# A change to a kernel

A Trainium2 kernel in raw Bass. Each change is traced through the code before it is run; then its result is given, and at the end why.

## The inputs

From the reference program:

~~~python
kernel_name = 'mk_gnn_resnorm_d4_gnn_r16_126f6d'
~~~

The reference program's inputs, by name, type and shape:

~~~text
x: float32 [6250, 128]
src: int32 [100000]
dst: int32 [100000]
L0_gnn_Wq: float32 [128, 128]
L0_gnn_Wk: float32 [128, 128]
L0_gnn_Wv: float32 [128, 128]
L0_gnn_Wo: float32 [128, 128]
L0_gnn_bo: float32 [128]
L0_gnn_W1: float32 [256, 128]
L0_gnn_b1: float32 [256]
L0_gnn_W2: float32 [128, 256]
L0_gnn_b2: float32 [128]
L0_gnn_bn1_w: float32 [128]
L0_gnn_bn1_b: float32 [128]
L0_gnn_bn2_w: float32 [128]
L0_gnn_bn2_b: float32 [128]
L1_gnn_Wq: float32 [128, 128]
L1_gnn_bq: float32 [128]
L1_gnn_Wk: float32 [128, 128]
L1_gnn_bk: float32 [128]
L1_gnn_Wv: float32 [128, 128]
L1_gnn_bv: float32 [128]
L1_gnn_Wskip: float32 [128, 128]
L1_gnn_bskip: float32 [128]
L1_gnn_Wbeta: float32 [384, 1]
L2_gnn_W1: float32 [128, 100]
L2_gnn_b1: float32 [100]
L2_gnn_W2: float32 [100, 100]
L2_gnn_b2: float32 [100]
L2_gnn_W3: float32 [100, 100]
L2_gnn_b3: float32 [100]
L2_gnn_W4: float32 [100, 128]
L2_gnn_b4: float32 [128]
L3_gnn_W1a: float32 [128, 256]
L3_gnn_b1a: float32 [256]
L3_gnn_W1b: float32 [256, 256]
L3_gnn_b1b: float32 [256]
L3_gnn_W2a: float32 [256, 256]
L3_gnn_b2a: float32 [256]
L3_gnn_W2b: float32 [256, 128]
L3_gnn_b2b: float32 [128]
~~~

## The kernel

This version passes the check below. Parts that the changes do not touch are left out, as marked.

~~~python
from contextlib import ExitStack
import concourse.bass as bass
from concourse import mybir
P = 128
NODES, EDGES, D = 6250, 100000, 128
BLOCKS = -(-NODES // P)
LAST = NODES - (BLOCKS - 1) * P
TILES = -(-EDGES // P)
GB = 7
GROUPS = BLOCKS // GB
GN = GB * P
HALF = 4
UNROLL = 2 * HALF
TURNS = -(-(TILES + BLOCKS - 1) // UNROLL)
# ... lines 15 to 21 left out
H1, C1 = 4, D // 4
HID = 100
A0 = D + H0 + 1
A1 = D + H1
# ... lines 26 to 32 left out
AX = mybir.AxisListType
ds = bass.ds
# ... lines 35 to 37 left out
WIDE = BLOCKS * WIN
# ... lines 39 to 53 left out
class Memory:
    def __init__(self, nc, ctx):
        def sb(name, n, dt=F32):
            return ctx.enter_context(nc.sbuf_tensor(name, [P, n], dt))
# ... lines 58 to 62 left out
        self.used = 0
# ... lines 64 to 70 left out
        self.sums = big
        self.gin_sums = big[:, BLOCKS * A0:]
        self.q = big[:, BLOCKS * A0:]
        self.score = big[:, 0:SC]
# ... lines 75 to 77 left out
        self.weight = big[:, 9000:9000 + SC]
        self.x_scratch = split(self.q[:, 5000:5000 + ROWS * (P + 1)], ROWS, P + 1)
        self.feat = take(BLOCKS * P)
        rows = take(UNROLL * 2 * D)
        self.rows = split(rows, UNROLL, 2 * D)
        self.hit = split(take(UNROLL * P), 2, HALF, P)
        self.hitT = split(take(UNROLL * P), 2, HALF, P)
        self.prod = take(HALF * D)
        self.msg = split(take(2 * HALF * A0), 2, HALF, A0)
# ... lines 87 to 92 left out
        self.src = take(COLS, I32)
        self.idx = take(UNROLL, I32)
        self.block = take(COLS, I32)
# ... lines 96 to 98 left out
        self.ring4 = split(take(4 * HALF * 2 * D), 4 * HALF, 2 * D)
        self.idx4 = take(4 * HALF, I32)
        self.hit4 = split(take(4 * HALF * P), 4, HALF, P)
        self.used = 0
# ... lines 103 to 122 left out
        self.used = 0
# ... lines 124 to 135 left out
        self.w, at = {}, 0
# ... lines 137 to 140 left out
        self.column, at = {}, 0
# ... lines 142 to 145 left out
        self.spread, at = {}, 0
# ... lines 147 to 161 left out
        self.gathered = [ctx.enter_context(nc.semaphore(f"gathered{k}")) for k in range(UNROLL)]
        self.gathered_before = 0
        self.stored_before = 0
        self.gathered4 = [ctx.enter_context(nc.semaphore(f"gathered4_{r}")) for r in range(4)]
        self.gathered4_before = 0
        self.pool_stored = [ctx.enter_context(nc.semaphore("pool_stored"))]
        self.ps = ctx.enter_context(nc.psum_tensor("ps", [P, 8 * 512], F32))
    def bank(self, k, n=512):
        return self.ps[:, 512 * k:512 * k + n]
class Where:
    def __init__(self, block, flag):
        self.block, self.flag = block, flag
# ... lines 174 to 199 left out
            def _(sp):
                for s in sems:
                    sp.sem_clear(s)
        self.block = self.ctx.enter_context(nc.Block())
# ... lines 204 to 208 left out
def copies(ap, axis, n):
    ap = ap.unsqueeze(axis)
    shape = list(ap.shape)
    shape[axis] = n
    return ap.broadcast_to(shape)
def group_rows(table, g):
    return table[ds(g * GN, GN), :].rearrange("(b p) f -> p b f", p=P)
def load_blocks(engine, regs, m, first):
    engine.load(regs, m.block[0:1, ds(first, HALF)])
    return [engine.snap(r, min_val=0, max_val=BLOCKS - 1) for r in regs]
def wait(engine, sem, n):
    if not (isinstance(n, int) and n <= 0):
        engine.wait_ge(sem, n)
def registers(nc, engine, name, n=HALF):
    return [engine.alloc_register(f"{name}{k}") for k in range(n)]
def plan(nc, m, t, again=False):
    with Phase(nc, "plan2" if again else "plan", "rows_in params_in made conv ranked compared counted stepped based "
# ... lines 226 to 258 left out
        def _(pool):
            pool.iota(ints[:, 0:COLS], [[1, COLS]], base=0, channel_multiplier=0).then_inc(made, 1)
            pool.iota(ints[:, COLS:COLS + ROWS], [[P, ROWS]], base=0, channel_multiplier=1).then_inc(made, 1)
            pool.memset(m.ones[:, :], 1.0).then_inc(made, 1)
        @block.vector
        def _(dve):
# ... lines 265 to 289 left out
            for j in range(ROWS):
                c = slice(j * P, (j + 1) * P)
                dve.tensor_scalar(m.pick0[:, c], tile_of[:, c], m.tile_id[:, j:j + 1], None, ALU.is_equal).then_inc(picked, 1)
                before = max(j - 1, 0)
# ... lines 294 to 296 left out
            dve.tensor_scalar(block_of, block_of, -float(P), None, ALU.mult).then_inc(based, 1)
            dve.tensor_tensor(m.rows.rearrange("p a b -> p (a b)")[:, 0:COLS], ramp, tile_of, ALU.subtract).then_inc(based, 1)
# ... lines 299 to 302 left out
            for j in range(ROWS):
                c = slice(j * P, (j + 1) * P)
                dve.tensor_tensor(m.local[:, c], m.ps[:, 1024 + j * P:1024 + (j + 1) * P], block_of[:, c], ALU.add).then_inc(done, 1)
                dve.tensor_copy(m.src[:, c], m.ps[:, 2048 + j * P:2048 + (j + 1) * P]).then_inc(done, 1)
        @block.tensor
        def _(pe):
# ... lines 309 to 314 left out
            for j in range(ROWS):
                pe.wait_ge(picked, 2 * (j + 1))
                c = slice(j * P, (j + 1) * P)
                for at, rows in ((1024, m.dst_rows[:, :]), (2048, src_f)):
                    out = m.ps[:, at + j * P:at + (j + 1) * P]
                    mm = pe.matmul(out, rows[:, c], m.pick0[:, c], start=True, stop=(j == 0))
                    if j:
                        mm = pe.matmul(out, rows[:, (j - 1) * P:j * P], m.pick1[:, c], start=False, stop=True)
                    mm.then_inc(drawn, 1)
def gathers(pool, m, table, f, idx_copied, issued, free, gathered):
    with pool.Fori(0, TURNS) as i:
        for h in range(2):
            pool.wait_ge(free, 2 * i + h + 1)
            pool.tensor_copy(m.idx[:, h * HALF:(h + 1) * HALF],
                             m.src[:, ds(i * UNROLL + h * HALF, HALF)]).then_inc(idx_copied, 1)
            pool.wait_ge(idx_copied, 2 * i + h + 1)
            pool.sem_inc(issued, 1)
            for k in range(h * HALF, (h + 1) * HALF):
                pool.indirect_dma_start(m.rows[:, k, 0:f], None, table,
                                        bass.IndirectOffsetOnAxis(m.idx[:, k:k + 1], 0)).then_inc(gathered[k], 16)
def gathers4(pool, m, table, f, idx_copied, issued, free, gathered):
# ... lines 336 to 348 stand in the diff
def hits(dve, m, h, first):
    return dve.tensor_tensor(m.hit[:, h], copies(m.number[:, :], 1, HALF),
                             copies(m.local[:, ds(first, HALF)], 2, P), ALU.is_equal)
def sum_rows(nc, m, tag, table, f, sums, width):
    with Phase(nc, tag, "idx_copied issued free used added hit_ready", m.gathered) as (
            block, idx_copied, issued, free, used, added, hit_ready, *gathered):
        before = m.gathered_before
        m.gathered_before += 16 * TURNS
        @block.gpsimd
        def _(pool):
            gathers(pool, m, table, f, idx_copied, issued, free, gathered)
        @block.tensor
        def _(pe):
            pe.sem_inc(free, 2)
            with pe.Fori(0, TURNS) as i:
                for h in range(2):
                    pe.wait_ge(hit_ready, 2 * i + h + 1)
                    for k in range(HALF):
                        slot = h * HALF + k
                        pe.wait_ge(gathered[slot], before + 16 * i + 16)
                        pe.wait_ge(added, i * UNROLL + slot + 1)
                        pe.matmul(m.bank(slot, f), m.hit[:, h, k, :], m.rows[:, slot, 0:f],
                                  start=True, stop=True).then_inc(used, 1)
                    pe.wait_ge(used, i * UNROLL + (h + 1) * HALF)
                    pe.sem_inc(free, 1)
        @block.vector
        def _(dve):
            regs = registers(nc, dve, tag)
            dve.sem_inc(added, UNROLL)
            with dve.Fori(0, TURNS) as i:
                for h in range(2):
                    hits(dve, m, h, i * UNROLL + h * HALF).then_inc(hit_ready, 1)
                for h in range(2):
                    at = load_blocks(dve, regs, m, i * UNROLL + h * HALF)
                    for k in range(HALF):
                        slot = h * HALF + k
                        to = sums[:, ds(at[k] * width, f)]
                        dve.wait_ge(used, i * UNROLL + slot + 1)
                        dve.wait_ge(added, UNROLL + i * UNROLL + slot)
                        dve.tensor_tensor(to, to, m.bank(slot, f), ALU.add).then_inc(added, 1)
def attend(nc, m, table):
    with Phase(nc, "at0", "idx_copied issued free used added hit_ready turned copied q_ready multiplied "
# ... lines 391 to 393 left out
        before = m.gathered4_before
# ... lines 395 to 397 left out
        def _(pool):
            gathers4(pool, m, table, 2 * D, idx_copied, issued, free, gathered)
        @block.tensor
        def _(pe):
            regs = registers(nc, pe, "at0pe")
            pe.sem_inc(free, 4)
            def products(j, r):
# ... lines 405 to 409 left out
                pe.wait_ge(used, (j + 2) * HALF)
                pe.sem_inc(free, 1)
            def turn(j, r):
                pe.wait_ge(hit_ready, j + 1)
                wait(pe, copied, j - 1)
# ... lines 415 to 417 left out
            def queries(j, h):
                at = load_blocks(pe, regs, m, j * HALF)
                pe.wait_ge(copied, j + 1)
                wait(pe, multiplied, j - 1)
                for k in range(HALF):
                    mm = pe.matmul(m.bank(6 + h)[:, k * P:(k + 1) * P], m.hitT[:, h, k, :],
                                   m.q[:, ds(at[k] * D, D)], start=True, stop=True)
                mm.then_inc(q_ready, 1)
            def half(j, r):
                turn(j + 2, (r + 2) % 4)
                products(j, r)
                queries(j + 2, r % 2)
            pe.sem_inc(used, HALF)
            turn(0, 0)
            turn(1, 1)
            queries(0, 0)
            queries(1, 1)
            for j in range(4):
                half(j, j)
            with pe.Fori(1, TURNS // 2) as i:
                for r in range(4):
                    half(4 * i + r, r)
        @block.scalar
        def _(act):
            def copy(j, h):
                act.wait_ge(turned, j + 1)
                wait(act, q_ready, j - 1)
                act.activation(m.hitT[:, h], m.bank(4 + h).rearrange("p (k n) -> p k n", k=HALF), ACT.Copy).then_inc(copied, 1)
            def exps(j, h):
                act.wait_ge(clipped, j + 1)
# ... lines 448 to 462 stand in the diff
            dve.memset(m.msg[:, :, :, D + H0:A0], 1.0).then_inc(ones_in, 1)
            dve.wait_ge(ones_in, 1)
            dve.sem_inc(added, HALF)
            def half(i, j, h, r, first=False):
                if not first:
                    at = load_blocks(dve, regs, m, (j - 1) * HALF)
                def add(k):
                    if first:
                        return
                    to = m.sums[:, ds(at[k] * A0, A0)]
                    dve.wait_ge(used, j * HALF + k + 1)
                    dve.wait_ge(added, j * HALF + k)
                    dve.tensor_tensor(to, to, m.bank(k, A0), ALU.add).then_inc(added, 1)
                rows = m.ring4[:, r * HALF:(r + 1) * HALF, :]
                dve.wait_ge(q_ready, j + 1)
                dve.wait_ge(gathered[r], before + 64 * i + 64)
                prod = m.prod[:, :].rearrange("p (k n) -> p k n", k=HALF)
                dve.tensor_tensor(prod, rows[:, :, 0:D],
                                  m.bank(6 + h).rearrange("p (k n) -> p k n", k=HALF), ALU.mult).then_inc(multiplied, 1)
                add(0)
                dve.wait_ge(multiplied, j + 1)
                dve.tensor_reduce(raw[:, h], m.prod[:, :].rearrange("p (n c) -> p n c", c=C0), AX.X, ALU.add).then_inc(reduced, 1)
                add(1)
                dve.wait_ge(reduced, j + 1)
# ... lines 487 to 489 left out
                wait(dve, used, j * HALF)
                hits4(dve, m, (r + 2) % 4, (j + 2) * HALF).then_inc(hit_ready, 1)
                add(3)
                dve.wait_ge(weights_ready, j + 1)
                dve.tensor_tensor(m.msg[:, h, :, 0:D].rearrange("p k (n c) -> p k n c", c=C0),
                                  rows[:, :, D:2 * D].rearrange("p k (n c) -> p k n c", c=C0),
                                  copies(m.msg[:, h, :, D:D + H0], 3, C0), ALU.mult).then_inc(weighted, 1)
            hits4(dve, m, 0, 0).then_inc(hit_ready, 1)
            hits4(dve, m, 1, HALF).then_inc(hit_ready, 1)
            half(0, 0, 0, 0, True)
            for j in range(1, 4):
                half(0, j, j % 2, j)
            with dve.Fori(1, TURNS // 2) as i:
                for r in range(4):
                    half(i, 4 * i + r, r % 2, r)
            at = load_blocks(dve, regs, m, (2 * TURNS - 1) * HALF)
            for k in range(HALF):
                to = m.sums[:, ds(at[k] * A0, A0)]
# ... lines 508 to 602 stand in the diff
            with act.Fori(0, TURNS) as i:
                for h in range(2):
                    act.wait_ge(added, i * UNROLL + (h + 1) * HALF)
                    act.activation(m.msg[:, h, :, D:A1],
                                   m.weight[:, ds((i * UNROLL + h * HALF) * H1, HALF * H1)].rearrange("p (k n) -> p k n", n=H1),
                                   ACT.Copy).then_inc(weights_ready, 1)
        @block.vector
# ... lines 610 to 641 stand in the diff
        turned_scores = m.stage_c[:, 0:H1 * P]
        turned_picks = m.stage_a[:, 0:2 * P]
        @block.tensor
        def _(pe):
            for j in range(ROWS):
                c = slice(j * P, (j + 1) * P)
                if j:
                    pe.wait_ge(copied, 2 * j)
                for h in range(H1):
# ... lines 651 to 653 left out
                pe.wait_ge(copied, 2 * (j + 1))
# ... lines 655 to 662 left out
        def _(act):
            for j in range(ROWS):
                act.wait_ge(turned, j + 1)
                if j:
                    act.wait_ge(placed, 2 * j - 1)
                act.activation(turned_scores, m.bank(0), ACT.Copy).then_inc(copied, 1)
                act.activation(turned_picks, m.bank(1, 2 * P), ACT.Copy).then_inc(copied, 1)
        @block.vector
        def _(dve):
            for j in range(ROWS):
                dve.wait_ge(placed, min(2 * (j + 2) - 1, 2 * ROWS - 1))
                dve.tensor_copy(m.srow[:, j], m.bank(2 + j % 2).rearrange("p (h e) -> p h e", h=H1)).then_inc(taken, 1)
# ... lines 675 to 752 left out
        def _(act):
            for j in range(ROWS):
                act.wait_ge(maxed, ROWS + j + 1)
                act.activation(m.srow[:, j], m.srow[:, j], ACT.Exp, scale=float(C1) ** -0.5).then_inc(exped, 1)
# ... lines 757 to 782 left out
def turn_blocks(pe, m, bank, of, rows=P):
# ... lines 784 to 813 left out
def project0(nc, m, t, table):
    with Phase(nc, "pr0", "loaded projected dve_out act_out stage_free zeroed", m.pool_stored) as (
            block, loaded, projected, dve_out, act_out, stage_free, zeroed, stored):
        before = m.stored_before
# ... lines 818 to 820 left out
        def _(sp):
            with sp.Fori(0, GROUPS) as g:
                sp.wait_ge(projected, g * GB + GB)
                sp.dma_start(m.stage_a[:, :], t["xT"][:, ds(g * GN, GN)]).then_inc(loaded, 16)
        @block.tensor
        def _(pe):
            pe.sem_inc(projected, GB)
            with pe.Fori(0, GROUPS) as g:
                pe.wait_ge(loaded, g * 16 + 16)
                for b in range(GB):
                    pe.wait_ge((dve_out, act_out)[b % 2], g * share[b % 2] + b // 2 + 1)
                    pe.matmul(m.bank(b, 3 * D), m.stage_a[:, b * P:(b + 1) * P], m.w["wqkv0"][:, 0, :],
                              start=True, stop=True).then_inc(projected, 1)
# ... lines 834 to 845 left out
        def _(act):
            act.sem_inc(act_out, share[1])
            with act.Fori(0, GROUPS) as g:
                act.wait_ge(stage_free, g + 1)
                for b in range(1, GB, 2):
                    act.wait_ge(projected, g * GB + GB + b + 1)
                    act.activation(m.q[:, ds((g * GB + b) * D, D)], m.bank(b)[:, 0:D], ACT.Copy)
                    act.activation(m.stage_c[:, b * 2 * D:(b + 1) * 2 * D], m.bank(b)[:, D:3 * D], ACT.Copy).then_inc(act_out, 1)
        @block.gpsimd
        def _(pool):
            pool.sem_inc(stage_free, 1)
            with pool.Fori(0, GROUPS) as g:
                pool.wait_ge(dve_out, (g + 2) * share[0])
                pool.wait_ge(act_out, (g + 2) * share[1])
                pool.dma_start(group_rows(table, g), blocks(m.stage_c[:, :], 2 * D)).then_inc(stored, 16)
                pool.wait_ge(stored, before + g * 16 + 16)
                pool.sem_inc(stage_free, 1)
# ... lines 863 to 880 left out
def attend_out(nc, m, t):
    with Phase(nc, "ao0", "loaded inv scaled_in turned copied out done degs rooted2 stats rooted scaled") as (
# ... lines 883 to 886 left out
        def _(sp):
            with sp.Fori(0, GROUPS) as g:
                sp.wait_ge(done, g + 1)
                sp.dma_start(m.stage_c[:, 0:GN], t["xT"][:, ds(g * GN, GN)]).then_inc(loaded, 16)
# ... lines 891 to 912 left out
        def _(pe):
            with pe.Fori(0, GROUPS) as g:
                pe.wait_ge(scaled_in, g + 1)
                turn_blocks(pe, m, 0, m.stage_a).then_inc(turned, 1)
                pe.wait_ge(copied, g + 1)
                feature_product(pe, m, 2, [(m.w["wo"][:, 0, :], m.stage_b)]).then_inc(out, 1)
        @block.scalar
        def _(act):
            with act.Fori(0, GROUPS) as g:
                act.wait_ge(turned, g + 1)
                act.activation(m.stage_b[:, :], m.ps[:, 0:GN], ACT.Copy).then_inc(copied, 1)
            act.wait_ge(degs, 1)
            act.activation(m.norm[:, :], deg, ACT.Sqrt).then_inc(rooted2, 1)
            batch_root(act, m, stats, rooted)
def feed_forward(nc, m):
    with Phase(nc, "ff0", "normed hidden relu0 relu1 out done stats rooted scaled") as (
# ... lines 929 to 931 left out
        def _(act):
            act.sem_inc(done, 1)
            with act.Fori(0, GROUPS) as g:
                act.wait_ge(done, g + 1)
                act.activation(m.stage_a[:, :], m.feat[:, ds(g * GN, GN)], ACT.Identity,
                               bias=m.shift, scale=m.scale).then_inc(normed, 1)
                act.wait_ge(hidden, g * 2 + 1)
                act.activation(act0, m.ps[:, 0:GN], ACT.Relu, bias=m.column["b1"][:, 0:1]).then_inc(relu0, 1)
            batch_root(act, m, stats, rooted)
        @block.tensor
        def _(pe):
            with pe.Fori(0, GROUPS) as g:
                pe.wait_ge(normed, g + 1)
                for o in range(2):
                    feature_product(pe, m, 2 * o, [(m.w["w1"][:, 0, o * P:(o + 1) * P], m.stage_a)]).then_inc(hidden, 1)
                pe.wait_ge(relu0, g + 1)
                pe.wait_ge(relu1, g + 1)
                feature_product(pe, m, 4, [(m.w["w2"][:, 0, :], act0), (m.w["w2"][:, 1, :], act1)]).then_inc(out, 1)
        @block.vector
        def _(dve):
            with dve.Fori(0, GROUPS) as g:
                dve.wait_ge(hidden, g * 2 + 2)
                dve.tensor_scalar(act1, m.ps[:, 1024:1024 + GN], m.column["b1"][:, 1:2], 0.0, ALU.add, ALU.max).then_inc(relu1, 1)
                dve.wait_ge(out, g + 1)
                dve.scalar_tensor_tensor(m.feat[:, ds(g * GN, GN)], m.ps[:, 2048:2048 + GN], m.column["b2"],
# ... lines 957 to 969 stand in the diff
            act.sem_inc(done, 1)
            with act.Fori(0, GROUPS) as g:
                act.wait_ge(done, g + 1)
                act.activation(m.stage_a[:, :], m.feat[:, ds(g * GN, GN)], ACT.Identity,
                               bias=m.shift, scale=m.scale).then_inc(normed, 1)
                take_roots(act, m, root, stats, rooted, g)
                act.wait_ge(lned, g * GB + GB)
                act.activation(m.x[:, ds(g * GN, GN)], m.stage_b[:, :], ACT.Copy).then_inc(xed, 1)
                act.wait_ge(turned2, g + 1)
                act.activation(m.stage_a[:, :], m.ps[:, 1024:1024 + GN], ACT.Copy).then_inc(copied2, 1)
# ... lines 980 to 982 left out
                act.sem_inc(done, 1)
        @block.tensor
        def _(pe):
            pe.sem_inc(evened, 4)
# ... lines 987 to 998 left out
        def _(dve):
            with dve.Fori(0, GROUPS) as g:
                dve.wait_ge(turned, g + 1)
                dve.tensor_tensor(m.stage_b[:, :], m.ps[:, 0:GN], m.x[:, ds(g * GN, GN)], ALU.add).then_inc(added, 1)
                dve.wait_ge(added, g + 1)
# ... lines 1004 to 1008 left out
                    at = (g * GB + b) * D
                    dve.tensor_tensor(m.q[:, ds(at, D)], ps[:, 0:D], bias[:, 0:D], ALU.add).then_inc(evac, 1)
                    dve.tensor_tensor(m.stage_c[:, b * 2 * D:(b + 1) * 2 * D], ps[:, D:3 * D], bias[:, D:3 * D],
                                      ALU.add).then_inc(evac, 1)
                    dve.tensor_tensor(m.feat[:, ds(at, D)], ps[:, 3 * D:4 * D], bias[:, 3 * D:4 * D], ALU.add).then_inc(evac, 1)
        @block.gpsimd
        def _(pool):
# ... lines 1016 to 1024 stand in the diff
            block, vec, gate, stats, summing, rooted, inverted, lned, turned, copied, xed, projected, placed, stored, done):
        root = m.small[:, 330:330 + GB]
        z = blocks(m.small[:, 200:200 + GB * H1], H1)
        logit, beta = m.small[:, 340:340 + GB], m.small[:, 350:350 + GB]
        wbeta = m.spread["wbeta"]
        steps = 11
        @block.vector
        def _(dve):
            dve.tensor_tensor(m.prod[:, 0:D], wbeta[:, 0:D], wbeta[:, 2 * D:3 * D], ALU.add).then_inc(vec, 1)
            dve.tensor_tensor(m.prod[:, D:2 * D], wbeta[:, D:2 * D], wbeta[:, 2 * D:3 * D], ALU.subtract).then_inc(vec, 1)
            dve.sem_inc(done, 1)
            with dve.Fori(0, GROUPS) as g:
                s = blocks(m.sums[:, ds(g * (GB * A1), GB * A1)], A1)
# ... lines 1038 to 1042 left out
                dve.tensor_scalar(z, s[:, :, D:A1], 1e-16, None, ALU.max).then_inc(vec, 1)
# ... lines 1044 to 1046 left out
                dve.tensor_tensor(blocks(a).rearrange("p b (n c) -> p b n c", c=C1),
                                  s[:, :, 0:D].rearrange("p b (n c) -> p b n c", c=C1), copies(z, 3, C1), ALU.mult).then_inc(vec, 1)
                dve.tensor_tensor(blocks(b), blocks(skip), copies(m.prod[:, D:2 * D], 1, GB), ALU.mult).then_inc(vec, 1)
                after(4)
                dve.tensor_tensor(blocks(c), blocks(a), copies(m.prod[:, 0:D], 1, GB), ALU.mult).then_inc(vec, 1)
# ... lines 1052 to 1054 left out
                dve.tensor_reduce(logit, blocks(b), AX.X, ALU.add).then_inc(vec, 1)
# ... lines 1056 to 1059 left out
                dve.tensor_tensor(blocks(c), blocks(c), copies(beta, 2, P), ALU.mult).then_inc(vec, 1)
# ... lines 1061 to 1088 left out
def plan_windows(nc, m, t, x_table):
    with Phase(nc, "pw", "rows_in made vec compared counted picked drawn kept") as (
# ... lines 1091 to 1100 left out
        def _(sp):
            for to, name in ((dst_i, "dst"), (src_i, "src")):
                sp.dma_start(to.rearrange("p (j e) -> p j e", e=P),
                             t[name].rearrange("(j p) e -> p j e", p=P)).then_inc(rows_in, 16)
            sp.dma_start(x_table.rearrange("(b p) f -> p b f", p=P), blocks(m.x[:, :])).then_inc(kept, 16)
            sp.wait_ge(rows_in, 32)
            sp.wait_ge(kept, 16)
        @block.gpsimd
        def _(pool):
            pool.iota(m.wint, [[1, WCOLS]], base=0, channel_multiplier=0).then_inc(made, 1)
            pool.memset(m.zeros, 0.0).then_inc(made, 1)
            pool.memset(m.slots, 0.0).then_inc(made, 1)
# ... lines 1113 to 1181 left out
        def _(pe):
# ... lines 1183 to 1187 left out
            for j in range(ROWS):
                pe.wait_ge(picked, j + 1)
                for k in range(8):
                    rows = (dst_f, src_f)[k // 4]
# ... lines 1192 to 1197 left out
def count_edges(nc, m, adj):
    with Phase(nc, "ce", "hot product moved added cleaned stored0 stored1 stored2 stored3") as (
            block, hot, product, moved, added, cleaned, *stored):
        bank = lambda h, k: m.bank(h * HALF + k, WIDE)
        @block.vector
        def _(dve):
            regs = registers(nc, dve, "cedve", UNROLL)
# ... lines 1205 to 1208 left out
            def half(j, h, at, first=False):
                if not first or j:
                    dve.wait_ge(product, j * HALF)
                for k in range(HALF):
# ... lines 1213 to 1220 left out
                    to = m.slots[:, ds(at[k], WIDE)]
# ... lines 1222 to 1246 left out
        def _(act):
            regs = registers(nc, act, "ceact", 4 * HALF)
            def half(j, h, at=None, whole=None, seen=None):
# ... lines 1250 to 1272 left out
        def _(sp):
            regs = [sp.alloc_register(f"cesp{k}") for k in range(3 * HALF)]
            def half(j, r, first=False):
# ... lines 1276 to 1278 left out
                for k in range(HALF):
                    slot, to_block, to_part = (sp.snap(v, min_val=0, max_val=most) for v, most in
# ... lines 1281 to 1297 left out
def first_parts(nc, m, table):
    with Phase(nc, "fp", "rows_in vec") as (block, rows_in, vec):
        rows = blocks(m.parts[1].bitcast(F32)[:, 0:BLOCKS * HID], HID)
        parts = m.parts[0][:, 0:BLOCKS * 3 * HID].rearrange("p (b t f) -> p b t f", t=3, f=HID)
        @block.sync
        def _(sp):
            sp.dma_start(rows, table.rearrange("(b p) f -> p b f", p=P)).then_inc(rows_in, 16)
            sp.wait_ge(rows_in, 16)
# ... lines 1306 to 1315 left out
def dense(nc, m, tag, adj, kind, f, source, fn=None, target=None, weights=(), biases=(), check=False, out=None):
# ... lines 1317 to 1324 left out
    with Phase(nc, tag, "loaded0 loaded1 loaded2 multiplied checked summed scaled turned copied hidden relued projected vec "
# ... lines 1326 to 1339 left out
        def _(sp):
            def load(b, k, i):
                wait(sp, multiplied, b - 2)
                if check:
                    wait(sp, checked, b - 2)
                rows = adj[b * P:(b + 1) * P, :] if isinstance(b, int) else adj[ds(b * P, P), :]
                sp.dma_start(m.adj[k], rows).then_inc(loaded[k], 16)
                if kind == "gin_end":
                    store(b - 3)
# ... lines 1349 to 1425 left out
        def _(dve):
            def finish(b, k, i):
# ... lines 1428 to 1450 left out
                if kind == "gcn":
                    dve.wait_ge(projected, b + 1)
                    then(dve.tensor_scalar(m.h[:, 0:fn], out_bank[:, 0:fn], here, None, ALU.mult))
                    rows = m.h[:, 0:fn]
# ... lines 1455 to 1458 left out
                if gin:
                    dve.wait_ge(projected, b + 1)
                    then(dve.tensor_tensor(m.h[:, 0:fn], out_bank[:, 0:fn], biases[1], ALU.add))
                    rows = m.h[:, 0:fn]
# ... lines 1463 to 1466 left out
                if end:
# ... lines 1468 to 1478 left out
                    rows = x
                if target is not None:
                    fo = D if end else fn
                    ho = -(-fo // D)
                    to = m.parts[target][:, ds(b * (3 * fo), 3 * fo)].rearrange("p (h t f) -> p h t f", h=ho, t=3)
# ... lines 1484 to 1498 left out
    def _(sp):
        with sp.Fori(0, GROUPS) as g:
            sp.wait_ge(placed, g + 1)
            if xed is not None:
                sp.wait_ge(xed, g + 1)
            sp.sem_inc(done, 1)
            sp.dma_start(group_rows(table, g), blocks(m.sums[:, ds(g * GN, GN)])[:, :, 0:f]).then_inc(stored, 16)
        sp.wait_ge(stored, 16 * GROUPS)
# ... lines 1507 to 1532 left out
        def _(act):
            with act.Fori(0, GROUPS) as g:
                act.wait_ge(turned, g + 1)
                act.activation(m.stage_b[0:HID, :], m.ps[0:HID, 0:GN], ACT.Relu, bias=bias[0:HID, :]).then_inc(relued, 1)
# ... lines 1537 to 1560 left out
        def _(act):
            with act.Fori(0, GROUPS) as g:
                take_roots(act, m, root, stats, rooted, g)
                act.wait_ge(lned, g * GB + GB)
                act.activation(m.x[:, ds(g * GN, GN)], m.stage_b[:, :], ACT.Copy).then_inc(xed, 1)
        @block.sync
        def _(sp):
            with sp.Fori(0, GROUPS) as g:
                sp.wait_ge(placed, g + 1)
                sp.wait_ge(xed, g + 1)
                sp.sem_inc(done, 1)
                sp.dma_start(group_rows(table, g), blocks(m.gin_sums[:, ds(g * GN, GN)])).then_inc(stored, 16)
            sp.wait_ge(stored, 16 * GROUPS)
# ... lines 1574 to 1616 left out
        def _(sp):
            with sp.Fori(0, GROUPS) as g:
                sp.wait_ge(placed, g + 1)
                sp.sem_inc(done, 1)
                sp.dma_start(group_rows(table, g), blocks(m.sums[:, ds(g * 2 * GN, 2 * GN)], 2 * D)).then_inc(stored, 16)
            sp.wait_ge(stored, 16 * GROUPS)
def gin_bank(m, b, n):
    return m.bank(6 + b % 2, n)
def gin_end(nc, m, out):
    with Phase(nc, "gf3", "staged turned copied0 copied1 hidden relu0 relu1 projected vec stats summing rooted inverted lned stored done") as (
# ... lines 1627 to 1663 left out
        def _(dve):
            a, b = m.stage_a[:, :], m.stage_b[:, :]
            with dve.Fori(0, GROUPS) as g:
# ... lines 1667 to 1671 left out
                dve.tensor_tensor(blocks(a), blocks(m.ps[:, 0:GN]), copies(m.spread["b2b"], 1, GB), ALU.add).then_inc(vec, 1)
# ... lines 1673 to 1677 left out
        def _(sp):
            with sp.Fori(0, GROUPS - 1) as g:
                sp.wait_ge(lned, g * GB + GB)
                sp.dma_start(group_rows(out, g), blocks(m.stage_c[:, 0:GN])).then_inc(stored, 16)
                sp.wait_ge(stored, g * 16 + 16)
                sp.sem_inc(done, 1)
            sp.wait_ge(lned, GROUPS * GB)
            first = (GROUPS - 1) * GN
            whole = (GB - 1) * P
            sp.dma_start(out[first:first + whole, :].rearrange("(b p) f -> p b f", p=P),
                         blocks(m.stage_c[:, 0:whole])).then_inc(stored, 16)
            sp.dma_start(out[first + whole:NODES, :], m.stage_c[0:LAST, whole:whole + P]).then_inc(stored, 16)
            sp.wait_ge(stored, 16 * (GROUPS + 1))
def restore(nc, m, x, sums):
    with Phase(nc, "re", "loaded") as (block, loaded):
        @block.sync
        def _(sp):
            sp.dma_start(blocks(m.x[:, :]), x.rearrange("(b p) f -> p b f", p=P)).then_inc(loaded, 16)
            sp.dma_start(blocks(m.sums[:, 0:BLOCKS * P])[:, :, 0:HID],
                         sums.rearrange("(b p) f -> p b f", p=P)).then_inc(loaded, 16)
            sp.wait_ge(loaded, 32)
def clear_sums(nc, m, n):
    with Phase(nc, "cs", "zeroed") as (block, zeroed):
        @block.vector
        def _(dve):
# ... lines 1703 to 1709 stand in the diff
        plan(nc, m, t)
        project0(nc, m, t, tables["kv"])
# ... lines 1712 to 1723 stand in the diff
        first_parts(nc, m, tables["h1"])
        layer = lambda c, w: dict(fn=w.shape[2], weights=[w], biases=[c])
        dense(nc, m, "d1", adj, "gcn", HID, 0, target=1, **layer(m.column["c1"], m.w["g2"]))
        dense(nc, m, "d2", adj, "gcn", HID, 1, target=0, **layer(m.column["c2"], m.w["g3"]))
        dense(nc, m, "d3", adj, "gcn", HID, 0, target=1, **layer(m.column["c3"], m.w["g4"]))
        dense(nc, m, "d4", adj, "gcn_end", D, 1, target=0, biases=[m.spread["c4"]])
        dense(nc, m, "d5", adj, "gin", D, 0, fn=2 * D, target=1, weights=[m.w["w1a"], m.w["w1b"]],
              biases=[m.column["b1a"], m.spread["b1b"]])
        dense(nc, m, "d6", adj, "gin_end", 2 * D, 1, fn=D, weights=[m.w["w2a"], m.w["w2b"]],
              biases=[m.column["b2a"], m.spread["b2b"]], check=True, out=out)
        Phase.flag = m.flag
        plan(nc, m, t, again=True)
        restore(nc, m, tables["x1"], tables["h1"])
        sum_rows(nc, m, "s1", tables["h1"], HID, m.sums, D)
        gcn_step(nc, m, "n1", m.w["g2"], m.column["c1"], HID, tables["h2"])
        sum_rows(nc, m, "s2", tables["h2"], HID, m.sums, D)
        gcn_step(nc, m, "n2", m.w["g3"], m.column["c2"], HID, tables["h3"])
        sum_rows(nc, m, "s3", tables["h3"], HID, m.sums, D)
        gcn_step(nc, m, "n3", m.w["g4"], m.column["c3"], D, tables["h4"])
        sum_rows(nc, m, "s4", tables["h4"], D, m.sums, D)
        gcn_end(nc, m, tables["x"])
        sum_rows(nc, m, "s5", tables["x"], D, m.gin_sums, D)
        gin_step(nc, m, tables["g"])
        sum_rows(nc, m, "s6", tables["g"], 2 * D, m.sums, 2 * D)
        gin_end(nc, m, out)
        Phase.flag = None
# ... lines 1750 to 1785 left out
~~~

## The check

Each version is built for the chip and then run in the instruction-level simulator with its race detector on. The run must end, and the outputs must be finite and agree with the reference within bounds. A version can fail by a data race, a semaphore race, a deadlock, NaN or inf, wrong values, a read of memory that it has not written, or a refusal by the build. The simulator fills memory that was never written with NaN and refuses most reads of bytes that still belong to an earlier tile. The race detector takes semaphore waits and drains, with what follows from them, as order. Queue order serves between TensorE's matmuls and transposes, except in the row-tile case below; on another engine it does not order a compute instruction's write after an earlier compute instruction's read, whatever the distance. It also counts as data races, when nothing orders them, two engines on one PSUM bank and 32-partition quadrant, reads included; two matmuls from different row tiles of one tiling mode into one bank and quadrant; and two Pool instructions in which different Q7 cores both read or both write the same 16 partitions, the cores being counted from each operand's start partition. A wait on an engine's compute instruction covers its earlier compute instructions. Most reads of SBUF or PSUM bytes last written under another tensor's name are refused, padding included.

## Change 1, to the kernel above

~~~diff
--- before.py
+++ after.py
@@ -336,13 +336,14 @@
     with pool.Fori(0, TURNS // 2) as i:
         for r in range(4):
             pool.wait_ge(free, 4 * i + r + 1)
-            pool.tensor_copy(m.idx4[:, r * HALF:(r + 1) * HALF],
-                             m.src[:, ds(i * (4 * HALF) + r * HALF, HALF)]).then_inc(idx_copied, 1)
             pool.wait_ge(idx_copied, 4 * i + r + 1)
             pool.sem_inc(issued, 1)
             for k in range(HALF):
                 pool.indirect_dma_start(m.ring4[:, r * HALF + k, 0:f], None, table,
                                         bass.IndirectOffsetOnAxis(m.idx4[:, r * HALF + k:r * HALF + k + 1], 0)).then_inc(gathered[r], 16)
+def copy_indices(act, m, j, r, issued, idx_copied):
+    wait(act, issued, j - 2)
+    act.activation(m.idx4[:, r * HALF:(r + 1) * HALF], m.src[:, ds(j * HALF, HALF)], ACT.Copy).then_inc(idx_copied, 1)
 def hits4(dve, m, r, first):
     return dve.tensor_tensor(m.hit4[:, r], copies(m.number[:, :], 1, HALF),
                              copies(m.local[:, ds(first, HALF)], 2, P), ALU.is_equal)
@@ -448,15 +449,21 @@
                 wait(act, used, j * HALF)
                 act.activation(m.msg[:, h, :, D:D + H0], raw[:, h].rearrange("p (k n) -> p k n", k=HALF),
                                ACT.Exp, scale=float(C0) ** -0.5).then_inc(weights_ready, 1)
+            copy_indices(act, m, 0, 0, issued, idx_copied)
+            copy_indices(act, m, 1, 1, issued, idx_copied)
+            copy_indices(act, m, 2, 2, issued, idx_copied)
             copy(0, 0)
             copy(1, 1)
-            for j in range(2):
-                exps(j, j)
-                copy(j + 2, j)
-            with act.Fori(1, TURNS) as i:
-                for h in range(2):
-                    exps(2 * i + h, h)
-                    copy(2 * i + h + 2, h)
+            copy_indices(act, m, 3, 3, issued, idx_copied)
+            for j in range(4):
+                exps(j, j % 2)
+                copy(j + 2, j % 2)
+                copy_indices(act, m, j + 4, j, issued, idx_copied)
+            with act.Fori(1, TURNS // 2) as i:
+                for r in range(4):
+                    exps(4 * i + r, r % 2)
+                    copy(4 * i + r + 2, r % 2)
+                    copy_indices(act, m, 4 * i + r + 4, r, issued, idx_copied)
         @block.vector
         def _(dve):
             regs = registers(nc, dve, "at0dve")
@@ -508,95 +515,128 @@
                 dve.wait_ge(used, 2 * TURNS * HALF + k + 1)
                 dve.wait_ge(added, 2 * TURNS * HALF + k)
                 dve.tensor_tensor(to, to, m.bank(k, A0), ALU.add).then_inc(added, 1)
-def score(nc, m, table):
-    with Phase(nc, "sc1", "idx_copied issued free hit_ready turned copied q_ready multiplied reduced", m.gathered) as (
-            block, idx_copied, issued, free, hit_ready, turned, copied, q_ready, multiplied, reduced, *gathered):
-        before = m.gathered_before
-        m.gathered_before += 16 * TURNS
+def score(nc, m, table, edge_values):
+    with Phase(nc, "sc1", "idx_copied issued free hit_ready turned copied q_ready multiplied reduced "
+               "kept0 kept1 kept2 kept3", m.gathered4) as (
+            block, idx_copied, issued, free, hit_ready, turned, copied, q_ready, multiplied, reduced,
+            kept0, kept1, kept2, kept3, *gathered):
+        before = m.gathered4_before
+        m.gathered4_before += 64 * (TURNS // 2)
+        kept = (kept0, kept1, kept2, kept3)
         @block.gpsimd
         def _(pool):
-            gathers(pool, m, table, D, idx_copied, issued, free, gathered)
+            gathers4(pool, m, table, 2 * D, idx_copied, issued, free, gathered)
+        @block.sync
+        def _(sp):
+            def keep(j, r, i):
+                sp.wait_ge(gathered[r], before + 64 * i + 64)
+                sp.dma_start(edge_values[ds(j * P, P), :].rearrange("p (k f) -> p k f", k=HALF),
+                             m.ring4[:, r * HALF:(r + 1) * HALF, D:2 * D]).then_inc(kept[r], 16)
+                if not (isinstance(j, int) and j == 0):
+                    sp.wait_ge(kept[r - 1], 16 * i + (16 if r else 0))
+                    sp.wait_ge(multiplied, j)
+                    sp.sem_inc(free, 1)
+            sp.sem_inc(free, 4)
+            for r in range(4):
+                keep(r, r, 0)
+            with sp.Fori(1, TURNS // 2) as i:
+                for r in range(4):
+                    keep(4 * i + r, r, i)
+            sp.wait_ge(kept[3], 16 * (TURNS // 2))
         @block.tensor
         def _(pe):
             regs = registers(nc, pe, "sc1pe")
-            pe.sem_inc(free, 2)
-            def queries(j, h, first=False):
+            def queries(j, h):
                 pe.wait_ge(hit_ready, j + 1)
-                if not first:
-                    pe.wait_ge(copied, j - 1)
+                wait(pe, copied, j - 1)
                 for k in range(HALF):
                     mm = pe.transpose(m.bank(4 + h)[:, k * P:(k + 1) * P], m.hit[:, h, k, :], m.ident[:, :])
                 mm.then_inc(turned, 1)
                 at = load_blocks(pe, regs, m, j * HALF)
                 pe.wait_ge(copied, j + 1)
-                if not first:
-                    pe.wait_ge(multiplied, j - 1)
+                wait(pe, multiplied, j - 1)
                 for k in range(HALF):
                     mm = pe.matmul(m.bank(6 + h)[:, k * P:(k + 1) * P], m.hitT[:, h, k, :],
                                    m.q[:, ds(at[k] * D, D)], start=True, stop=True)
                 mm.then_inc(q_ready, 1)
-            queries(0, 0, True)
-            queries(1, 1, True)
+            queries(0, 0)
+            queries(1, 1)
             with pe.Fori(1, TURNS) as i:
                 queries(2 * i, 0)
                 queries(2 * i + 1, 1)
         @block.scalar
         def _(act):
-            def copy(j, h, first=False):
+            def half(j, r):
                 act.wait_ge(turned, j + 1)
-                if not first:
-                    act.wait_ge(q_ready, j - 1)
-                act.activation(m.hitT[:, h], m.bank(4 + h).rearrange("p (k n) -> p k n", k=HALF), ACT.Copy).then_inc(copied, 1)
-            copy(0, 0, True)
-            copy(1, 1, True)
-            with act.Fori(1, TURNS) as i:
-                copy(2 * i, 0)
-                copy(2 * i + 1, 1)
+                wait(act, q_ready, j - 1)
+                act.activation(m.hitT[:, r % 2], m.bank(4 + r % 2).rearrange("p (k n) -> p k n", k=HALF), ACT.Copy).then_inc(copied, 1)
+                copy_indices(act, m, j + 4, r, issued, idx_copied)
+            for j in range(4):
+                copy_indices(act, m, j, j, issued, idx_copied)
+            for j in range(4):
+                half(j, j)
+            with act.Fori(1, TURNS // 2) as i:
+                for r in range(4):
+                    half(4 * i + r, r)
         @block.vector
         def _(dve):
             prod = m.prod[:, :].rearrange("p (k n) -> p k n", k=HALF)
-            def scores(i, j, h):
+            def half(i, j, r):
+                dve.wait_ge(turned, j)
+                hits(dve, m, (r + 1) % 2, (j + 1) * HALF).then_inc(hit_ready, 1)
                 dve.wait_ge(q_ready, j + 1)
-                for k in range(HALF):
-                    dve.wait_ge(gathered[h * HALF + k], before + 16 * i + 16)
-                dve.tensor_tensor(prod, m.rows[:, h * HALF:(h + 1) * HALF, 0:D],
-                                  m.bank(6 + h).rearrange("p (k n) -> p k n", k=HALF), ALU.mult).then_inc(multiplied, 1)
+                dve.wait_ge(gathered[r], before + 64 * i + 64)
+                if not (isinstance(j, int) and j == 0):
+                    dve.wait_ge(reduced, j)
+                dve.tensor_tensor(prod, m.ring4[:, r * HALF:(r + 1) * HALF, 0:D],
+                                  m.bank(6 + r % 2).rearrange("p (k n) -> p k n", k=HALF), ALU.mult).then_inc(multiplied, 1)
                 dve.wait_ge(multiplied, j + 1)
-                dve.sem_inc(free, 1)
                 dve.tensor_reduce(m.score[:, ds(j * HALF * H1, HALF * H1)],
                                   m.prod[:, :].rearrange("p (n c) -> p n c", c=C1), AX.X, ALU.add).then_inc(reduced, 1)
-                dve.wait_ge(reduced, j + 1)
-            def next_hits(j, h):
-                dve.wait_ge(turned, j)
-                hits(dve, m, h, j * HALF).then_inc(hit_ready, 1)
             hits(dve, m, 0, 0).then_inc(hit_ready, 1)
-            with dve.Fori(0, TURNS) as i:
-                next_hits(2 * i + 1, 1)
-                scores(i, 2 * i, 0)
-                next_hits(2 * i + 2, 0)
-                scores(i, 2 * i + 1, 1)
+            hits(dve, m, 1, HALF).then_inc(hit_ready, 1)
+            first = True
+            for r in range(4):
+                if r:
+                    half(0, r, r)
+                else:
+                    dve.wait_ge(q_ready, 1)
+                    dve.wait_ge(gathered[0], before + 64)
+                    dve.tensor_tensor(prod, m.ring4[:, 0:HALF, 0:D],
+                                      m.bank(6).rearrange("p (k n) -> p k n", k=HALF), ALU.mult).then_inc(multiplied, 1)
+                    dve.wait_ge(multiplied, 1)
+                    dve.tensor_reduce(m.score[:, 0:HALF * H1],
+                                      m.prod[:, :].rearrange("p (n c) -> p n c", c=C1), AX.X, ALU.add).then_inc(reduced, 1)
+            with dve.Fori(1, TURNS // 2) as i:
+                for r in range(4):
+                    half(i, 4 * i + r, r)
             dve.memset(m.score[:, STEPS * H1:SC], 0.0).then_inc(reduced, 1)
-def sum_values(nc, m, table):
-    with Phase(nc, "va1", "idx_copied issued free used added hit_ready weights_ready weighted", m.gathered) as (
-            block, idx_copied, issued, free, used, added, hit_ready, weights_ready, weighted, *gathered):
-        before = m.gathered_before
-        m.gathered_before += 16 * TURNS
-        @block.gpsimd
-        def _(pool):
-            gathers(pool, m, table, D, idx_copied, issued, free, gathered)
+def sum_values(nc, m, edge_values):
+    with Phase(nc, "va1", "used added hit_ready weights_ready weighted read0 read1 read2 read3") as (
+            block, used, added, hit_ready, weights_ready, weighted, read0, read1, read2, read3):
+        read = (read0, read1, read2, read3)
+        @block.sync
+        def _(sp):
+            def load(j, r):
+                wait(sp, weighted, j - 3)
+                sp.dma_start(m.ring4[:, r * HALF:(r + 1) * HALF, 0:D],
+                             edge_values[ds(j * P, P), :].rearrange("p (k f) -> p k f", k=HALF)).then_inc(read[r], 16)
+            for r in range(4):
+                load(r, r)
+            with sp.Fori(1, TURNS // 2) as i:
+                for r in range(4):
+                    load(4 * i + r, r)
         @block.tensor
         def _(pe):
-            pe.sem_inc(free, 2)
             with pe.Fori(0, TURNS) as i:
                 for h in range(2):
                     j = 2 * i + h
                     pe.wait_ge(hit_ready, j + 1)
                     pe.wait_ge(weighted, j + 1)
                     pe.wait_ge(weights_ready, j + 1)
+                    pe.wait_ge(added, j * HALF + HALF)
                     for k in range(HALF):
-                        slot = h * HALF + k
-                        pe.wait_ge(added, i * UNROLL + slot + 1)
-                        pe.matmul(m.bank(slot, A1), m.hit[:, h, k, :], m.msg[:, h, k, 0:A1],
+                        pe.matmul(m.bank(h * HALF + k, A1), m.hit[:, h, k, :], m.msg[:, h, k, 0:A1],
                                   start=True, stop=True).then_inc(used, 1)
         @block.scalar
         def _(act):
@@ -610,32 +650,38 @@
         def _(dve):
             regs = registers(nc, dve, "va1")
             dve.sem_inc(added, UNROLL)
-            def weigh(i, j, h):
-                hits(dve, m, h, j * HALF).then_inc(hit_ready, 1)
+            def half(i, j, r):
+                h = r % 2
+                first = isinstance(j, int) and j < 2
+                if not first:
+                    at = load_blocks(dve, regs, m, (j - 2) * HALF)
                 for k in range(HALF):
-                    dve.wait_ge(gathered[h * HALF + k], before + 16 * i + 16)
-                dve.tensor_tensor(m.msg[:, h, :, 0:D].rearrange("p k (n c) -> p k n c", c=C1),
-                                  m.rows[:, h * HALF:(h + 1) * HALF, 0:D].rearrange("p k (n c) -> p k n c", c=C1),
-                                  copies(m.weight[:, ds(j * HALF * H1, HALF * H1)].rearrange("p (k n) -> p k n", n=H1), 3, C1),
-                                  ALU.mult).then_inc(weighted, 1)
-                dve.wait_ge(weighted, j + 1)
-                dve.sem_inc(free, 1)
-            def adds(j, h):
+                    if not first:
+                        to = m.sums[:, ds(at[k] * A1, A1)]
+                        if k == 0:
+                            dve.wait_ge(used, (j - 1) * HALF)
+                        dve.wait_ge(added, j * HALF + k)
+                        dve.tensor_tensor(to, to, m.bank(h * HALF + k, A1), ALU.add).then_inc(added, 1)
+                    if k == 1:
+                        hits(dve, m, h, j * HALF).then_inc(hit_ready, 1)
+                    if k == 2:
+                        dve.wait_ge(read[r], 16 * i + 16)
+                        dve.tensor_tensor(m.msg[:, h, :, 0:D].rearrange("p k (n c) -> p k n c", c=C1),
+                                          m.ring4[:, r * HALF:(r + 1) * HALF, 0:D].rearrange("p k (n c) -> p k n c", c=C1),
+                                          copies(m.weight[:, ds(j * HALF * H1, HALF * H1)].rearrange("p (k n) -> p k n", n=H1), 3, C1),
+                                          ALU.mult).then_inc(weighted, 1)
+            for j in range(4):
+                half(0, j, j)
+            with dve.Fori(1, TURNS // 2) as i:
+                for r in range(4):
+                    half(i, 4 * i + r, r)
+            for j in (2 * TURNS - 2, 2 * TURNS - 1):
                 at = load_blocks(dve, regs, m, j * HALF)
                 for k in range(HALF):
                     to = m.sums[:, ds(at[k] * A1, A1)]
                     dve.wait_ge(used, j * HALF + k + 1)
                     dve.wait_ge(added, UNROLL + j * HALF + k)
-                    dve.tensor_tensor(to, to, m.bank(h * HALF + k, A1), ALU.add).then_inc(added, 1)
-            weigh(0, 0, 0)
-            weigh(0, 1, 1)
-            adds(0, 0)
-            with dve.Fori(1, TURNS) as i:
-                weigh(i, 2 * i, 0)
-                adds(2 * i - 1, 1)
-                weigh(i, 2 * i + 1, 1)
-                adds(2 * i, 0)
-            adds(2 * TURNS - 1, 1)
+                    dve.tensor_tensor(to, to, m.bank(j % 2 * HALF + k, A1), ALU.add).then_inc(added, 1)
 def softmax_rows(nc, m):
     with Phase(nc, "sr1", "turned copied placed taken") as (block, turned, copied, placed, taken):
         by_step = m.score.rearrange("p (s h) -> p h s", h=H1)
@@ -957,13 +1003,13 @@
                                          m.stage_a[:, :], ALU.add, ALU.add).then_inc(done, 1)
             dve.wait_ge(done, GROUPS + 1)
             batch_stats(dve, m, stats, m.column["n2w"], m.column["n2b"], rooted, scaled)
-def project1(nc, m, t, keys, values):
+def project1(nc, m, t, table):
     with Phase(nc, "pr1", "normed turned added stats summing rooted inverted lned turned2 copied2 xed projected "
                "evened evac stage_free done kept", m.pool_stored) as (
             block, normed, turned, added, stats, summing, rooted, inverted, lned, turned2, copied2, xed, projected,
             evened, evac, stage_free, done, kept, stored):
         before = m.stored_before
-        m.stored_before += 32 * GROUPS
+        m.stored_before += 16 * GROUPS
         root = m.small[:, 330:330 + GB]
         @block.scalar
         def _(act):
@@ -1016,9 +1062,8 @@
             kv = blocks(m.stage_c[:, :], 2 * D)
             with pool.Fori(0, GROUPS) as g:
                 pool.wait_ge(evac, g * 3 * GB + 3 * GB)
-                pool.dma_start(group_rows(keys, g), kv[:, :, 0:D]).then_inc(stored, 16)
-                pool.dma_start(group_rows(values, g), kv[:, :, D:2 * D]).then_inc(stored, 16)
-                pool.wait_ge(stored, before + g * 32 + 32)
+                pool.dma_start(group_rows(table, g), kv).then_inc(stored, 16)
+                pool.wait_ge(stored, before + g * 16 + 16)
                 pool.sem_inc(stage_free, 1)
 def skip_gate(nc, m, table):
     with Phase(nc, "sg1", "vec gate stats summing rooted inverted lned turned copied xed projected placed stored done") as (
@@ -1703,7 +1748,8 @@
             dve.memset(m.sums[:, 0:n], 0.0).then_inc(zeroed, 1)
 def program(nc, t, out):
     tables = {n: nc.dram_tensor(f"table_{n}", (BLOCKS * P, f), F32, kind="Internal").ap() for n, f in
-              (("kv", 2 * D), ("k", D), ("v", D), ("h1", HID), ("h2", HID), ("h3", HID), ("h4", D), ("x", D), ("g", 2 * D), ("x1", D))}
+              (("kv", 2 * D), ("kv1", 2 * D), ("h1", HID), ("h2", HID), ("h3", HID), ("h4", D), ("x", D), ("g", 2 * D), ("x1", D))}
+    edge_values = nc.dram_tensor("edge_values", (2 * TURNS * P, HALF * D), F32, kind="Internal").ap()
     adj = nc.dram_tensor("adjacency", (ADJ_BLOCKS * P, SLOTS * WIDE), BF16, kind="Internal").ap()
     with ExitStack() as ctx:
         m = Memory(nc, ctx)
@@ -1712,12 +1758,12 @@
         attend(nc, m, tables["kv"])
         attend_out(nc, m, t)
         feed_forward(nc, m)
-        project1(nc, m, t, tables["k"], tables["v"])
-        score(nc, m, tables["k"])
+        project1(nc, m, t, tables["kv1"])
+        score(nc, m, tables["kv1"], edge_values)
         softmax_rows(nc, m)
         softmax_weights(nc, m)
         clear_sums(nc, m, BLOCKS * A1)
-        sum_values(nc, m, tables["v"])
+        sum_values(nc, m, edge_values)
         skip_gate(nc, m, tables["h1"])
         plan_windows(nc, m, t, tables["x1"])
         count_edges(nc, m, adj)
~~~

### Trace

1. Hunks in order.
- `gathers4`: Pool's `tensor_copy` into `m.idx4` goes. The new helper `copy_indices` makes that copy on the scalar engine after `wait(act, issued, j - 2)` and increments `idx_copied`.
- `attend`, scalar block: three index copies, `copy(0,0)`, `copy(1,1)`, a fourth index copy, then `exps`/`copy`/index copy for j+4, unrolled by four.
- `score`: moves to `ring4`/`idx4`/`gathered4`, gathers 2*D columns, and gets an SP block that stores values to `edge_values` with kept0..3 and `free`. The vector order changes.
- `sum_values`: no gathers. SP loads `edge_values` into `ring4` with read0..3, and the adds trail by two halves.
- `project1`: one table store per group, so `stored` rises by 16.
- `program`: table `kv1`, DRAM `edge_values`, new call arguments.

2. Constants. TILES = ceil(100000/128) = 782 and BLOCKS = ceil(6250/128) = 49. TILES + BLOCKS - 1 = 830, UNROLL = 8, so TURNS = ceil(830/8) = 104 and TURNS // 2 = 52. Four halves per trip give 208 halves, numbered 0 to 207. Each has HALF = 4 tiles, so the tile columns are 0 to 831.

3. `gathers4` after the change. Half j does `pool.wait_ge(free, 4 * i + r + 1)`, then `pool.wait_ge(idx_copied, 4 * i + r + 1)`, then `pool.sem_inc(issued, 1)`, then four indirect DMAs. The whole function stands in the diff. `issued` rises by one per half, so it ends at 52 * 4 = 208.

4. Is the operand of the new copy legal and exact? It is an I32 to I32 ACTIVATE with Copy, SBUF to SBUF. The engine computes in fp32, and the indices are node numbers of at most a few thousand, far below 2^24. The values survive. Pool's DMA waits for `idx_copied` before it reads the indices, which orders the read after the write.

5. Can the scalar engine overwrite indices that a gather is still reading? In `attend`, `copy_indices(act, m, j + 4, j, ...)` writes slot j%4, which gather j reads. The wait is for `issued` >= j+2, which only shows that Pool had gone past issuing gather j; that is not completion. Yet the same queue has earlier passed `act.wait_ge(clipped, j + 1)` in `exps(j)`. The printed vector lines wait on `gathered[r]` at `before + 64 * i + 64` before the product of half j, then on `multiplied` and `reduced`, with the clip after that (lines 487 to 489 are left out). The gather's completion is thus behind the new write, and the overwrite closes.

6. First trips of `attend`, for a start-up deadlock. Index copies 0, 1 and 2 wait for -2, -1 and 0, which `wait` skips, so `idx_copied` = 3. Pool runs halves 0, 1 and 2 with `free` = 4, giving `issued` = 3. `copy(0,0)` and `copy(1,1)` need `turned` 1 and 2, which PE gives from hits 0 and 1. Index copy 3 waits for `issued` >= 1, which is met. After `exps(0)` and `copy(2)`, index copy 4 waits for `issued` >= 2, which is met. Half 4 on Pool then needs `free` >= 5, which PE gives in half 0 once `used` allows. The start runs through.

7. Middle trip, i = 20, r = 1, j = 81. Index copy 85 waits for `issued` >= 83, meaning Pool has reached half 82. Pool's half 82 needs `idx_copied` >= 83, made by copy 82 after `exps(78)`, and `free` >= 83, meaning PE has finished about half 78. Neither depends on `exps(81)`. This closes.

8. Last trip, i = 51, with the argument reaching `copy_indices` as 4*51 + r + 4:
- r = 0: argument 208, `wait(act, issued, 206)`, met.
- r = 1: argument 209, waits for 207, met after Pool's half 206.
- r = 2: argument 210, waits for 208, met after Pool's half 207.
- r = 3: argument 211, waits for 209.

Step 3 gave `issued` a final value of 208. Can anything supply the 209th increment? Pool's block in `attend` is only the `gathers4` call. The printed PE, scalar and vector lines use `issued` nowhere but in `copy_indices`, and the left-out fragments of `attend` sit within products, turn, clipping and setup. The call is unguarded: `wait` skips only integer values <= 0, while here the value is a loop expression. The scalar queue therefore stops at that wait.

9. Does the same tail occur where every line is printed? In `score`, `half(4 * i + r, r)` on the scalar engine ends with `copy_indices(act, m, j + 4, r, issued, idx_copied)`. At j = 207 it waits for `issued` >= 209, and `gathers4` again gives 208. No other line of `score` increments `issued`, and that function stands whole in the diff. The wait for 209 cannot be met there even if an unseen line rescued `attend`.

10. Source columns of the surplus copies. Argument 211 reads columns 844 to 847 of `m.src`. Its width COLS must cover 832 tile columns in rows of 128, since the plan loops `ROWS` chunks of P, so ROWS is at least 7 and COLS at least 896. The read is in bounds.

11. `score`, SP side. `keep(j)` waits for gather j, stores its values, then for j > 0 waits for the kept count of half j-1 and `multiplied` >= j before `free`. At r = 0, i = 1 it waits `kept[-1]`, which is kept3, for 16: half 3. Both readers of ring slot j-1 are finished. `free` reaches 4 + 207 = 211, and Pool needs 208. The index rewrite in this phase is weaker: the scalar engine's `half(j)` waits only on `turned`, `q_ready` >= j-1 and `issued` before rewriting the slot of gather j. `q_ready` >= j-1 goes back through `multiplied` only to about half j-4, so gather j's completion is not proved. That is a possible race on idx4, later than the hang in `attend`.

12. `sum_values`. `load(j)` waits for `weighted` >= j-3, so half j-4 has read the ring slot. The vector engine's `dve.wait_ge(used, (j - 1) * HALF)` covers half j-2's matmuls before hit and msg are rewritten. `added` starts at 8; the adds for half j-2 end at (j-2)*4 + 4 + 8 = 4j + 4, which is PE's `added` threshold `j * HALF + HALF`. This agrees.

13. `project1`. One store per group adds 16, the wait is `before + g * 16 + 16`, and `m.stored_before += 16 * GROUPS` matches. `kv1` is 2*D wide, and `score` gathers 2*D.

14. Weighing. The wait for 209 on a semaphore that ends at 208 is met on every schedule, first in `attend` at the end of its last trip, then in `score`. The unproved index rewrite in `score` comes in a later phase, which the run would not reach. The forecast is a run that never ends, with the scalar engine stuck on `issued`.

Verdict before the run: it deadlocks (chance of passing: 4 in 100).

### Result

The version deadlocked.

~~~text
DeadlockException: Deadlock detected!
simulate(): machine quiescent with 5 timeline(s) still parked — deadlock:
  The program has branches, so an instruction said to be still to come may never run.
  Core 0: ACT is stuck at I-16369 (FusedRegOps, just before kernel.py:346): at0_issued (Sem132) is 208 and must be >= 209. Everything found on this core that adds to it has run; PL I-606 (EventSemaphore, just before kernel.py:342) is the last in program order.
  Core 0: DVE is stuck at I-2047 (EventSemaphore, just after kernel.py:517): barrier_Pool_Activation_PE_DVE_SP_release (Sem97) is 0 and must be >= 1. PL I-2052 (EventSemaphore) would add 4, but comes 1 instruction after I-2051, where PL is stuck; 64 more instructions would add to it.
  Core 0: PL is stuck at I-2051 (EventSemaphore): barrier_Pool_Activation_PE_DVE_SP_gather (Sem96) is 3 and must be >= 4. ACT I-2042 (Drain) would add 1, but comes 5 instructions after I-16369, where ACT is stuck; 256 more instructions would add to it.
  Core 0: SP is stuck at I-2049 (EventSemaphore, just before kernel.py:202): barrier_Pool_Activation_PE_DVE_SP_release (Sem97) is 0 and must be >= 1. PL I-2052 (EventSemaphore) would add 4, but comes 1 instruction after I-2051, where PL is stuck; 64 more instructions would add to it.
  Core 0: PE is stuck at I-2045 (EventSemaphore): barrier_Pool_Activation_PE_DVE_SP_release (Sem97) is 0 and must be >= 1. PL I-2052 (EventSemaphore) would add 4, but comes 1 instruction after I-2051, where PL is stuck; 64 more instructions would add to it.
~~~

## Trying a fix

Step 8 found it: ACT's stuck wait on at0_issued, 208 against 209, is surplus index copy 211, and step 9 gives its twin in score. One more Pool increment after the last gathers serves both. Step 11's unproved index rewrite is closed as well.

~~~diff
--- before.py
+++ after.py
@@ -342,4 +342,5 @@
                 pool.indirect_dma_start(m.ring4[:, r * HALF + k, 0:f], None, table,
                                         bass.IndirectOffsetOnAxis(m.idx4[:, r * HALF + k:r * HALF + k + 1], 0)).then_inc(gathered[r], 16)
+    pool.sem_inc(issued, 1)
 def copy_indices(act, m, j, r, issued, idx_copied):
     wait(act, issued, j - 2)
@@ -567,16 +568,17 @@
         @block.scalar
         def _(act):
-            def half(j, r):
+            def half(i, j, r):
                 act.wait_ge(turned, j + 1)
                 wait(act, q_ready, j - 1)
                 act.activation(m.hitT[:, r % 2], m.bank(4 + r % 2).rearrange("p (k n) -> p k n", k=HALF), ACT.Copy).then_inc(copied, 1)
+                act.wait_ge(gathered[r], before + 64 * i + 64)
                 copy_indices(act, m, j + 4, r, issued, idx_copied)
             for j in range(4):
                 copy_indices(act, m, j, j, issued, idx_copied)
             for j in range(4):
-                half(j, j)
+                half(0, j, j)
             with act.Fori(1, TURNS // 2) as i:
                 for r in range(4):
-                    half(4 * i + r, r)
+                    half(i, 4 * i + r, r)
         @block.vector
         def _(dve):
@@ -611,4 +613,5 @@
                 for r in range(4):
                     half(i, 4 * i + r, r)
+            dve.wait_ge(reduced, 2 * TURNS)
             dve.memset(m.score[:, STEPS * H1:SC], 0.0).then_inc(reduced, 1)
 def sum_values(nc, m, edge_values):
~~~

Pool now raises issued to 209 in both phases, so copy 211 passes. In score, gather j needs only index copy j, made four halves earlier, so the new wait closes no cycle and orders the rewrite. The wait for 208 reductions restores the order before the memset. The left-out lines and phases never reached remain the risk; the printed counts of sum_values agree. Chance of passing: 80 in 100.

The patched version passed the check.

The run confirms that 209 increments let both phases end; the patched version was not run on a chip. It cures the fault and keeps the four-half look-ahead. Index groups 208 to 211 are still copied for no gather. In `score` ACT now also waits for gather j. The forecast's "needs only index copy j" is false: Pool also does `pool.wait_ge(free, 4 * i + r + 1)`; no cycle follows. No run tested the wait for 208 reductions or the gather wait alone.

## Why change 1 failed

The rule is plain in the code: a wait above a semaphore's final count is never met when the semaphore only rises. A chip would hang too; the Trainium skill's debugging guide names unsatisfiable semaphore waits as a cause of hangs. The passing kernel had Pool copy the indices itself after its wait on `free`, with no look-ahead, so no index copy asked for an increment that belonged to a later half.

The trace in hindsight. The forecast before the first run was right, and step 8 decided it. Step 11 is incomplete: beside `q_ready` it leaves `turned` unfollowed, which reaches further, through the hits of half j behind `multiplied` >= j - 1, to half j - 2. Gather j is still unproved, so its suspicion of a race on `idx4` in `score` stands, likely but not run. The patched version does not have that fault: ACT waits on `gathered[r]` for half j before it rewrites the slot. Steps 5 and 8 leaned partly on left-out lines of `attend`; the message settles that nothing else adds to `issued`. Step 9's hang in `score` was never run by itself, since `attend` stopped the failing version first.

To carry over. When a copy is moved to another engine and runs ahead of its consumer by a fixed distance, compute the wait value of its last trip and compare it with the total that is ever added to that semaphore, inside the consumer's loop and outside it.
